# A change to a kernel

A Trainium2 kernel in Tile for eight cores. Each change is traced through the code before it is run; then its result is given, and at the end why.

## The inputs

From the reference program:

~~~python
kernel_name = 'mk_decoder_postln_d1_seqx_r8_69216d'
~~~

The reference program's inputs, by name, type and shape, before any split over the cores:

~~~text
x: bfloat16 [2, 256, 256]
ctx_2048: bfloat16 [2, 512, 256]
L0_attn_W_q: bfloat16 [256, 256]
L0_attn_W_kv: bfloat16 [256, 256]
L0_attn_W_o: bfloat16 [256, 256]
L0_xattn_wq: bfloat16 [256, 2048]
L0_xattn_wk: bfloat16 [256, 512]
L0_xattn_wv: bfloat16 [256, 512]
L0_xattn_wo: bfloat16 [2048, 256]
L0_xattn_wk_ctx: bfloat16 [256, 512]
L0_xattn_wv_ctx: bfloat16 [256, 512]
L0_xattn_q_norm_w: bfloat16 [128]
L0_xattn_k_norm_w: bfloat16 [128]
L0_ffn_w_gate: bfloat16 [1024, 256]
L0_ffn_w_up: bfloat16 [1024, 256]
L0_ffn_w_down: bfloat16 [256, 1024]
~~~

## The kernel

This version passes the check below. Parts that the changes do not touch are left out, as marked.

~~~python
import numpy as np
import ml_dtypes
from concourse import mybir
import concourse.bass as bass
BF = mybir.dt.bfloat16
F32 = mybir.dt.float32
U16 = mybir.dt.uint16
I32 = mybir.dt.int32
AF = mybir.ActivationFunctionType
ALU = mybir.AluOpType
AX = mybir.AxisListType
GROUPS = [list(range(8))]
NEG = -1.0e30
SAFE = 60.0
def input_shard_spec():
    g = ("core_a", "core_b")
    r = ("core_a", "core_b", "hbm")
    return {
        "x": ("hbm", None, None),
        "ctx_2048": ("hbm", None, None),
        "L0_xattn_wq": (None, g),
        "L0_xattn_wk": (None, g),
# ... lines 23 to 42 left out
    ft = np.zeros((128, 192))
# ... lines 44 to 49 left out
        ft[c, fa] = ua.T
        ft[c, fb] = ub.T
# ... lines 52 to 57 left out
    ident = np.eye(128)
    ones = np.ones((128, 128))
    tri = np.triu(ones)
    c1 = np.concatenate([ident, ft], 1)
    cen = np.eye(256) - 1.0 / 256
    cen = cen.reshape(2, 128, 256).transpose(1, 0, 2).reshape(128, 512)
    c1b = np.concatenate([tri, ones, bo, gd[0].T, gd[1].T], 1)
# ... lines 65 to 71 left out
    blk = np.zeros((128, 128))
# ... lines 73 to 77 left out
def _quant(nc, pool, x, o, nr, mfrac, maxn, tag, spread, eng=None, am=None):
    v = nc.vector
    eng = eng or v
    kk = 1.5 * 2.0 ** 7 * 2.0 ** -mfrac
    lim = maxn / 4
    P, w = x.shape
    mk = lambda s, nm: pool.tile(s, BF, name=f"{nm}{tag}")
    cb = lambda z: z.rearrange("p (r c b) -> p r c b", r=nr, b=4)
    bc = lambda z: z.rearrange("p (r b c) -> p r b c", r=nr, b=4)
    blocks = lambda z: cb(z).rearrange("p r c b -> p r b c") if spread else bc(z)
    if am is None:
        am = mk([P, nr, 4], "am")
        first = lambda lo=0, hi=nr: v.tensor_reduce(out=am[:, lo:hi], in_=blocks(x)[:, lo:hi], axis=AX.X, op=ALU.max, apply_absolute_value=True)
    else:
        first = None
    pw, iv, xn, ex, t = mk([P, nr, 4], "pw"), mk([P, nr, 4], "iv"), mk([P, w], "xn"), mk([P, w], "ex"), mk([P, w], "tq")
    def scaled(dst, src, z, dst_spread):
        if spread:
            return eng.tensor_tensor(out=cb(dst), in0=cb(src), in1=z[:].unsqueeze(2).broadcast_to([P, nr, 32, 4]), op=ALU.mult)
        d = cb(dst).rearrange("p r c b -> p r b c") if dst_spread else bc(dst)
        return eng.tensor_tensor(out=d, in0=bc(src), in1=z[:].unsqueeze(3).broadcast_to([P, nr, 4, 32]), op=ALU.mult)
    u = lambda z: z[:].bitcast(U16)
    return dict(
        am=first,
        pw=lambda: v.tensor_scalar(out=u(pw), in0=u(am), scalar1=0x7F80, scalar2=None, op0=ALU.bitwise_and),
        iv=lambda: v.tensor_scalar(out=u(iv), in0=u(pw), scalar1=-1.0, scalar2=float(0x7F00), op0=ALU.mult, op1=ALU.add),
        xn=lambda: scaled(xn[:], x, iv, False),
        cl=lambda: v.tensor_scalar(out=xn[:], in0=xn[:], scalar1=lim, scalar2=-lim, op0=ALU.min, op1=ALU.max),
        mk=lambda: v.tensor_scalar(out=u(ex), in0=u(xn), scalar1=0x7F80, scalar2=None, op0=ALU.bitwise_and),
        mx=lambda: v.tensor_scalar(out=ex[:], in0=ex[:], scalar1=0.25, scalar2=kk, op0=ALU.max, op1=ALU.mult),
        ad=lambda: v.tensor_tensor(out=t[:], in0=xn[:], in1=ex[:], op=ALU.add),
        sb=lambda: v.tensor_tensor(out=t[:], in0=t[:], in1=ex[:], op=ALU.subtract),
        ou=lambda: scaled(o, t[:], pw, True),
    )
def kernel(tc, ins, outs):
    nc = tc.nc
    out = outs[0]
    d1, d1b, dc, d2 = (nc.inline_tensor(t, name=f"tab{i}") for i, t in enumerate(_tables()))
    V, S, G, T = nc.vector, nc.scalar, nc.gpsimd, nc.tensor
    ET = mybir.EngineType
    ORDERED = {ET.PE, ET.Activation, ET.DVE}
    I = ins
    with tc.sbuf_pool(name="sb", bufs=1) as sb, tc.sbuf_pool(name="rot", bufs=3) as rot, \
            tc.psum_pool(name="pa", bufs=4) as pa, tc.psum_pool(name="pc", bufs=2) as pcl, tc.psum_pool(name="psc", bufs=2) as psc:
        def st(shape, dt, name):
            return sb.tile(shape, dt, name=name)
        def A(shape, dt, name):
            return pa.tile(shape, dt, name=name, tag="a")
        def C(shape, dt, name):
            return pcl.tile(shape, dt, name=name, tag="c")
        def Q(shape, dt, name):
            return psc.tile(shape, dt, name=name, tag="s")
        def load(eng, shape, src, name):
            t = st(shape, BF, name)
            eng.dma_start(out=t[:], in_=src)
            return t
        kp = lambda ap: ap.rearrange("(k p) d -> p k d", p=128)
        S.preload_act_table_set("natural_log_exp_and_others")
        x_nat = load(nc.sync, [128, 2, 256], kp(I["x"][0]), "x_nat")
        c1 = load(nc.scalar, [128, 320], d1[:, :], "c1")
        wq0 = load(nc.sync, [128, 2, 256], kp(I["L0_attn_W_q"][:, :]), "wq0")
        wkv0 = load(nc.scalar, [128, 2, 256], kp(I["L0_attn_W_kv"][:, :]), "wkv0")
        c1b = load(nc.sync, [128, 640], d1b[:, :], "c1b")
        wo0 = load(nc.gpsimd, [128, 2, 256], kp(I["L0_attn_W_o"][:, :]), "wo0")
        cen = load(nc.sync, [128, 512], dc[:, :], "cen")
        wffn = st([128, 768], BF, "wffn")
        nc.sync.dma_start(out=wffn[:, 0:256], in_=I["L0_ffn_w_gate"][:, :])
        nc.sync.dma_start(out=wffn[:, 256:512], in_=I["L0_ffn_w_up"][:, :])
        ctx = load(nc.gpsimd, [128, 4, 256], kp(I["ctx_2048"][0]), "ctx")
        nc.sync.dma_start(out=wffn[:, 512:768].rearrange("p (k c) -> p k c", k=2), in_=kp(I["L0_ffn_w_down"][:, :]))
        wkvc = st([128, 2, 256], BF, "wkvc")
        nc.sync.dma_start(out=wkvc[:, :, 0:128], in_=kp(I["L0_xattn_wk_ctx"][:, :]))
        nw = st([1, 2, 128], BF, "nw")
        nc.sync.dma_start(out=nw[:, 0, :], in_=I["L0_xattn_q_norm_w"][:].partition_broadcast(1))
        nc.sync.dma_start(out=nw[:, 1, :], in_=I["L0_xattn_k_norm_w"][:].partition_broadcast(1))
        wq = load(nc.gpsimd, [128, 2, 512], kp(I["L0_xattn_wq"][:, :]), "wq")
        c2 = load(nc.sync, [128, 1152], d2[:, :], "c2")
        nc.sync.dma_start(out=wkvc[:, :, 128:256], in_=kp(I["L0_xattn_wv_ctx"][:, :]))
        wkv = st([128, 2, 256], BF, "wkv")
        nc.sync.dma_start(out=wkv[:, :, 0:128], in_=kp(I["L0_xattn_wk"][:, :]))
        nc.sync.dma_start(out=wkv[:, :, 128:256], in_=kp(I["L0_xattn_wv"][:, :]))
        wo = load(nc.sync, [128, 4, 256], kp(I["L0_xattn_wo"][:, :]), "wo")
        ident = c1[:, 0:128]
        ft = c1[:, 128:320]
        tri = c1b[:, 0:128]
        ones = c1b[:, 128:256]
        bones = c1b[:, 256:384]
        gm = (c1b[:, 384:512], c1b[:, 512:640])
        cenv = cen[:].rearrange("p (k c) -> p k c", k=2)
        cosT = c2[:, 0:256]
# ... lines 168 to 172 left out
        blk = c2[:, 1024:1152]
        eps5 = st([128, 1], F32, "eps5")
        V.memset(eps5[:], 1e-5)
        eps6 = st([128, 1], F32, "eps6")
        V.memset(eps6[:], 1e-6)
        va = st([128, 6, 129], BF, "va")
        V.memset(va[:, :, 128:129], 1.0)
        def rsqrt(dst, src, tag, bias=None, scale=1.0, mid=F32):
            l = rot.tile(list(dst.shape), mid, name=f"ln{tag}")
            if bias is None:
                S.activation(out=l[:], in_=src, func=AF.Ln, scale=scale)
            else:
                S.activation(out=l[:], in_=src, func=AF.Ln, bias=bias[0:dst.shape[0], :], scale=scale)
            return S.activation(out=dst, in_=l[:], func=AF.Exp, scale=-0.5)
        tok = lambda t: slice(t * 128, (t + 1) * 128)
        front = tc.manual_schedule(engines=ORDERED)
        front.__enter__()
        xT_p = A([128, 2, 256], BF, "xT_p")
        for k in range(2):
            for t in range(2):
                T.transpose(xT_p[:, k, tok(t)], x_nat[:, t, k * 128:(k + 1) * 128], ident)
        xT = st([128, 2, 256], BF, "xT")
        V.tensor_copy(out=xT[:], in_=xT_p[:])
        wpq = st([128, 2, 256], BF, "wpq")
        wq_p = A([128, 2, 256], F32, "wpq_p")
        for m in range(2):
            for k in range(2):
                T.matmul(wq_p[:, m, k * 128:(k + 1) * 128], lhsT=wq0[:, k, m * 128:(m + 1) * 128], rhs=ft[:, 0:128], start=True, stop=True)
        S.copy(out=wpq[:], in_=wq_p[:])
        wpk = st([128, 2, 384], BF, "wpk")
        for m in range(2):
            w_p = A([128, 384], F32, "wpk_p")
            for k in range(2):
                T.matmul(w_p[:, k * 192:(k + 1) * 192], lhsT=wkv0[:, k, m * 128:(m + 1) * 128], rhs=ft, start=True, stop=True)
            V.tensor_copy(out=wpk[:, m, :], in_=w_p[:])
        kvh = st([128, 2, 2, 192], BF, "kvh")
        ssk = st([128, 2, 2, 8], F32, "ssk")
        rsk1 = st([128, 2, 2, 8], F32, "rsk1")
        rsT = st([128, 2, 256], BF, "rsT")
        q1T = st([128, 2, 2, 128], BF, "q1T")
        prod = st([128, 2, 2, 2, 128], BF, "prod")
        q1_p, kv_p, ssT_p = [], [], []
        def s1_q(t):
            p = A([128, 2, 128], F32, "q1_p")
            q1_p.append(p)
            for o in range(2):
                for k in range(2):
                    T.matmul(p[:, o, :], lhsT=wpq[:, k, o * 128:(o + 1) * 128], rhs=xT[:, k, tok(t)], start=k == 0, stop=k == 1)
        def s1_kv(t):
            p = A([128, 2, 192], F32, "kv1_p")
            kv_p.append(p)
            for k in range(2):
                T.matmul(p[:], lhsT=xT[:, k, tok(t)], rhs=wpk[:, k, :], start=k == 0, stop=k == 1)
        def s1_sqT(t):
            sqT = rot.tile([128, 256], BF, name="sqT")
            S.activation(out=sqT[:], in_=q1_p[t][:].rearrange("p o t -> p (o t)"), func=AF.Square)
            ss = Q([128, 256], F32, "ssT_p")
            ssT_p.append(ss)
            T.matmul(ss[:], lhsT=bones, rhs=sqT[:], start=True, stop=True)
        def s1_sqk(t):
            sq = rot.tile([128, 2, 128], F32, name="sq")
            S.activation(out=sq[:], in_=kv_p[t][:, :, 0:128], func=AF.Square)
            s1_sqs[t] = sq
        s1_sqs = {}
        def s1_red(t):
            V.tensor_reduce(out=ssk[:, t], in_=s1_sqs[t][:].rearrange("p k (a h c) -> p k h a c", a=2, h=8), axis=AX.XY, op=ALU.add)
        def s1_rsk(t):
            rsqrt(rsk1[:, t], ssk[:, t], "s1")
        def s1_rsT(t):
            rsqrt(rsT[:, t], ssT_p[t][:], "qT")
        def s1_norm(t):
            for k in range(2):
                V.tensor_tensor(out=kvh[:, t, k].rearrange("p (a h c) -> p a h c", a=3, h=8),
                                in0=kv_p[t][:, k].rearrange("p (a h c) -> p a h c", a=3, h=8),
                                in1=rsk1[:, t, k].unsqueeze(1).unsqueeze(3).broadcast_to([128, 3, 8, 8]), op=ALU.mult)
        def s1_qn(t):
            V.tensor_tensor(out=q1T[:, t], in0=q1_p[t][:], in1=rsT[:, t].rearrange("p (o t) -> p o t", o=2), op=ALU.mult)
        def s1_scan(t):
            kc = Q([128, 2, 2, 128], F32, "kc_p")
            for j in range(2):
                for k in range(2):
                    c = slice(j * 64, j * 64 + 128)
                    if t == 0:
                        T.matmul(kc[:, j, k, :], lhsT=kvh[:, 0, k, c], rhs=tri, start=True, stop=True)
                    else:
                        T.matmul(kc[:, j, k, :], lhsT=kvh[:, 0, k, c], rhs=ones, start=True, stop=False)
                        T.matmul(kc[:, j, k, :], lhsT=kvh[:, 1, k, c], rhs=tri, start=False, stop=True)
            kcs[t] = kc
        kcs = {}
        def s1_prod(t):
            V.tensor_tensor(out=prod[:, t], in0=kcs[t][:], in1=q1T[:, t].unsqueeze(1).broadcast_to([128, 2, 2, 128]), op=ALU.mult)
        x1T = st([128, 2, 256], BF, "x1T")
        mm = st([128, 2, 2, 256], BF, "mm")
        xc_p = {}
        def s1_res(t):
            p = A([128, 2, 128], F32, "xc_p")
            xc_p[t] = p
            for o in range(2):
                for k in range(2):
                    T.matmul(p[:, o, :], lhsT=cenv[:, k, o * 128:(o + 1) * 128], rhs=xT[:, k, tok(t)], start=(o == 0 and k == 0), stop=False)
        def s1_out(t):
            p = xc_p[t]
            for o in range(2):
                for j in range(2):
                    for k in range(2):
                        T.matmul(p[:, o, :], lhsT=mm[:, j, k, o * 128:(o + 1) * 128], rhs=prod[:, t, j, k, :], start=False, stop=(o == 1 and j == 1 and k == 1))
        def s1_var1(t):
            p = xc_p[t]
            sq = rot.tile([128, 2, 128], BF, name="sqx")
            S.activation(out=sq[:], in_=p[:], func=AF.Square)
            rstd1[t] = sq
        def s1_var2(t):
            sq = rstd1[t]
            v = Q([128, 128], F32, "var_p")
            for o in range(2):
                T.matmul(v[:], lhsT=ones, rhs=sq[:, o, :], start=o == 0, stop=o == 1)
            rstd = rot.tile([128, 128], F32, name="rstd1")
            rsqrt(rstd[:], v[:], "x1", bias=eps5, scale=1.0 / 256)
            rstd1[t] = rstd
        rstd1 = {}
        def s1_apply(t):
            p, rstd = xc_p[t], rstd1[t]
            V.tensor_tensor(out=x1T[:, :, tok(t)], in0=p[:], in1=rstd[:].unsqueeze(1).broadcast_to([128, 2, 128]), op=ALU.mult)
        woT = st([128, 2, 256], BF, "woT")
        def mix1():
            woT_p = C([128, 2, 256], F32, "woT_p")
            for k in range(2):
                for o in range(2):
                    T.matmul(woT_p[:, k, :], lhsT=wo0[:, o, k * 128:(k + 1) * 128], rhs=cenv[:, o, :], start=o == 0, stop=o == 1)
            S.copy(out=woT[:], in_=woT_p[:])
        mps = []
        def mix2():
            for j in range(2):
                m_p = C([128, 2, 256], F32, "mm_p")
                mps.append(m_p)
                for k in range(2):
                    T.matmul(m_p[:, k, :], lhsT=gm[j], rhs=woT[:, k, :], start=True, stop=True)
        def mix3():
            for j in range(2):
                S.copy(out=mm[:, j], in_=mps[j][:])
        kT = st([128, 768], BF, "kT")
        rsk = st([128, 2], F32, "rsk")
        cT = st([128, 2, 512], BF, "cT")
        def ctx_T():
            for k in range(2):
                cp = C([128, 512], BF, "cT_p")
                for t in range(4):
                    T.transpose(cp[:, tok(t)], ctx[:, t, k * 128:(k + 1) * 128], ident)
                cps[k] = cp
        cps = {}
        def ctx_Tc(k):
            V.tensor_copy(out=cT[:, k, :], in_=cps[k][:])
        wcol = st([128, 3], F32, "wcol")
        tabs = st([128, 4, 256], BF, "tabs")
        def norm_tables():
            wc = C([128, 2], F32, "wc_p")
            for j in range(2):
                T.matmul(wc[:, j:j + 1], lhsT=nw[0:1, j, :], rhs=ident[0:1, 0:1], start=True, stop=True)
            V.tensor_copy(out=wcol[:, 0:2], in_=wc[:])
            V.tensor_scalar(out=wcol[:, 2:3], in0=wc[:, 0:1], scalar1=float(128.0 ** -0.5), scalar2=None, op0=ALU.mult)
        def rope_tables():
            for j, w in enumerate((2, 1)):
                G.tensor_scalar(out=tabs[:, 2 * j], in0=cosT, scalar1=wcol[:, w:w + 1], scalar2=1.0, op0=ALU.mult, op1=ALU.mult)
                last = G.tensor_scalar(out=tabs[:, 2 * j + 1], in0=sinT, scalar1=wcol[:, w:w + 1], scalar2=1.0, op0=ALU.mult, op1=ALU.mult)
            return last.ins
        cx = {}
        def ctx_k1a():
            p = C([128, 512], F32, "ck_p")
            for k in range(2):
                T.matmul(p[:], lhsT=wkvc[:, k, 0:128], rhs=cT[:, k, :], start=k == 0, stop=k == 1)
            cx["p"] = p
        def ctx_k1b():
            p = cx["p"]
            sq = st([128, 512], BF, "sqc")
            S.activation(out=sq[:], in_=p[:], func=AF.Square)
            cx.update(p=p, sq=sq)
        def ctx_k2():
            sq = cx["sq"]
            ps = Q([128, 512], F32, "cs_p")
            T.matmul(ps[:], lhsT=ones, rhs=sq[:], start=True, stop=True)
            cx.update(ps=ps)
        def ctx_ln():
            cx["ln"] = st([128, 512], F32, "lnc")
            S.activation(out=cx["ln"][:], in_=cx["ps"][:], func=AF.Ln, bias=eps6[:], scale=1.0 / 128)
        def ctx_exp():
            cx["rs"] = st([128, 512], BF, "rsc")
            S.activation(out=cx["rs"][:], in_=cx["ln"][:], func=AF.Exp, scale=-0.5)
        def ctx_kT():
            V.scalar_tensor_tensor(out=kT[:, 0:512], in0=cx["p"][:], scalar=wcol[:, 1:2], in1=cx["rs"][:], op0=ALU.mult, op1=ALU.mult)
        def ctx_v():
            pv = C([128, 4, 128], F32, "cv_p")
            for t in range(4):
                for k in range(2):
                    T.matmul(pv[:, t, :], lhsT=cT[:, k, tok(t)], rhs=wkvc[:, k, 128:256], start=k == 0, stop=k == 1)
            cx["pv"] = pv
        def ctx_vc():
            V.tensor_copy(out=va[:, 0:4, 0:128], in_=cx["pv"][:])
        flag = st([1, 1], I32, "flag")
        def bound_flag():
            wm = st([1, 2], F32, "wm")
            V.tensor_reduce(out=wm[:], in_=nw[:], axis=AX.X, op=ALU.max, apply_absolute_value=True)
            bound = st([1, 1], F32, "bound")
            V.tensor_tensor(out=bound[:], in0=wm[:, 0:1], in1=wm[:, 1:2], op=ALU.mult)
            V.tensor_scalar(out=flag[:], in0=bound[:], scalar1=float(128.0 ** 0.5), scalar2=SAFE, op0=ALU.mult, op1=ALU.is_gt)
        qT = st([128, 2, 4, 128], BF, "qT")
        oT = st([128, 4, 256], BF, "oT")
        qp, kvp, sqs, rsq, tabq = {}, {}, {}, {}, {}
        bc4 = lambda z: z.unsqueeze(1).broadcast_to([128, 4, 128])
        def proj_q(t):
            p = A([128, 4, 128], F32, "q_p")
            qp[t] = p
            for h in range(4):
                for k in range(2):
                    T.matmul(p[:, h, :], lhsT=wq[:, k, h * 128:(h + 1) * 128], rhs=x1T[:, k, tok(t)], start=k == 0, stop=k == 1)
        def proj_kv(t):
            r = A([128, 4, 128], F32, "kv_p")
            kvp[t] = r
            for k in range(2):
                T.matmul(r[:, 0, :], lhsT=wkv[:, k, 0:128], rhs=x1T[:, k, tok(t)], start=k == 0, stop=k == 1)
            for k in range(2):
                T.matmul(r[:, 1, :], lhsT=x1T[:, k, tok(t)], rhs=wkv[:, k, 128:256], start=k == 0, stop=k == 1)
        def proj_sq(t):
            sq = rot.tile([128, 4, 128], BF, name="sqq")
            S.activation(out=sq[:], in_=qp[t][:], func=AF.Square)
            sk = rot.tile([128, 128], BF, name="sqk")
            S.activation(out=sk[:], in_=kvp[t][:, 0, :], func=AF.Square)
            sqs[t] = (sq, sk)
        def proj_ssq(t):
            ss = (Q if t == 0 else C)([128, 4, 128], F32, "ssq_p")
            T.matmul(ss[:], lhsT=ones, rhs=sqs[t][0][:], start=True, stop=True)
            rsq[t] = ss
        def proj_rs(t):
            rs = rot.tile([128, 512], BF, name="rsq")
            rsqrt(rs[:], rsq[t][:].rearrange("p h t -> p (h t)"), "q", bias=eps6, scale=1.0 / 128)
            rsq[t] = rs
        def proj_rope(t):
            ta = rot.tile([128, 4, 128], BF, name="ta")
            tb = rot.tile([128, 4, 128], BF, name="tb")
            V.tensor_tensor(out=ta[:], in0=qp[t][:], in1=bc4(tabs[:, 0, tok(t)]), op=ALU.mult)
            V.tensor_tensor(out=tb[:], in0=qp[t][:], in1=bc4(tabs[:, 1, tok(t)]), op=ALU.mult)
            tabq[t] = (ta, tb)
        def rope_pe(t):
            ta, tb = tabq[t]
            acc = C([128, 4, 128], F32, "acc_p")
            T.matmul(acc[:], lhsT=ident, rhs=ta[:], start=True, stop=False)
            T.matmul(acc[:], lhsT=perm, rhs=tb[:], start=False, stop=True)
            tabq[t] = acc
        def proj_k(t):
            r = kvp[t]
            ka = rot.tile([128, 128], BF, name="ka")
            kb = rot.tile([128, 128], BF, name="kb")
            V.tensor_tensor(out=ka[:], in0=r[:, 0, :], in1=tabs[:, 2, tok(t)], op=ALU.mult)
            V.tensor_tensor(out=kb[:], in0=r[:, 0, :], in1=tabs[:, 3, tok(t)], op=ALU.mult)
            kab[t] = (ka, kb)
        kab = {}
        def k_pe(t):
            r = kvp[t]
            ka, kb = kab[t]
            T.matmul(r[:, 2, :], lhsT=ident, rhs=ka[:], start=True, stop=False)
            T.matmul(r[:, 2, :], lhsT=perm, rhs=kb[:], start=False, stop=True)
            T.matmul(r[:, 3, 0:1], lhsT=sqs[t][1][:], rhs=ones[:, 0:1], start=True, stop=True)
        def proj_qT(t):
            V.tensor_tensor(out=qT[:, t], in0=tabq[t][:], in1=rsq[t][:].rearrange("p (h t) -> p h t", h=4), op=ALU.mult)
        def proj_kT(t):
            if t == 0:
                S.copy(out=kT[:, 512:640], in_=kvp[t][:, 2, :])
            else:
                V.tensor_copy(out=kT[:, 640:768], in_=kvp[t][:, 2, :])
        def proj_v(t):
            V.tensor_copy(out=va[:, 4 + t, 0:128], in_=kvp[t][:, 1, :])
        def proj_rsk(t):
            rsqrt(rsk[:, t:t + 1], kvp[t][:, 3, 0:1], "k", bias=eps6, scale=1.0 / 128)
        pT = [st([128, 5 + t, 4, 128], BF, f"pT{t}") for t in range(2)]
        ob = {}
        def score(t, c):
            sT = Q([128, 4, 128], F32, "sT")
            diag = c == 4 + t
            if diag:
                T.matmul(sT[:], lhsT=ident, rhs=maskT.unsqueeze(1).broadcast_to([128, 4, 128]), start=True, stop=False)
            T.matmul(sT[:], lhsT=kT[:, c * 128:(c + 1) * 128], rhs=qT[:, t], start=not diag, stop=True)
            S.activation(out=pT[t][:, c], in_=sT[:], func=AF.Exp, scale=rsk[:, c - 4:c - 3] if c >= 4 else 1.0)
        order = ((4, 0, 1, 2, 3), (0, 1, 2, 3, 4, 5))
        def av(t, c):
            first, last = c == order[t][0], c == order[t][-1]
            if first:
                ob[t] = [A([128, 2, 129], F32, "o_p") for _ in range(2)]
            for h in range(4):
                T.matmul(ob[t][h // 2][:, h % 2, :], lhsT=pT[t][:, c, h, :], rhs=va[:, c, :], start=(first and h % 2 == 0), stop=(last and h % 2 == 1))
        ons = {}
        def fin_norm(t):
            on = rot.tile([128, 4, 128], BF, name="on")
            ons[t] = on
            rl = rot.tile([128, 2, 2], F32, name="rl")
            for g in (1, 0):
                V.reciprocal(out=rl[:, g, :], in_=ob[t][g][:, :, 128])
            for g in range(2):
                if g and t:
                    for h in (2, 3):
                        S.activation(out=on[:, h, :], in_=ob[t][1][:, h - 2, 0:128], func=AF.Copy, scale=rl[:, 1, h - 2:h - 1])
                else:
                    V.tensor_tensor(out=on[:, 2 * g:2 * g + 2, :], in0=ob[t][g][:, :, 0:128], in1=rl[:, g, :].unsqueeze(2).broadcast_to([128, 2, 128]), op=ALU.mult)
        def fin_T(t):
            op = C([128, 4, 128], BF, "oT_p")
            for h in range(4):
                T.transpose(op[:, h, :], ons[t][:, h, :], ident)
            if t:
                S.copy(out=oT[:, 2:4, tok(t)], in_=op[:, 2:4])
                V.tensor_copy(out=oT[:, 0:2, tok(t)], in_=op[:, 0:2])
            else:
                V.tensor_copy(out=oT[:, :, tok(t)], in_=op[:])
        send = st([128, 8, 2, 32], BF, "send")
        pp, sent = {}, []
        def wo_res(t):
            pp[t] = [C([128, 128], F32, "wo_p"), A([128, 128], F32, "wo_p")]
            for o in range(2):
                T.matmul(pp[t][o][:], lhsT=qident, rhs=x1T[:, o, tok(t)], start=True, stop=False)
        def wo_out(t):
            for o in range(2):
                for h in range(4):
                    T.matmul(pp[t][o][:], lhsT=wo[:, h, o * 128:(o + 1) * 128], rhs=oT[:, h, tok(t)], start=False, stop=h == 3)
            for o in range(2):
                dst = send[:, :, o, 16 * t:16 * t + 16]
                src = pp[t][o][:].rearrange("p (j s) -> p s j", s=8)
                if o:
                    sent.append(S.copy(out=dst, in_=src))
                else:
                    V.tensor_copy(out=dst, in_=src)
        def warm(n, junk):
            for _ in range(n):
                last = T.matmul(junk[:], lhsT=ident, rhs=c2[:, 0:512], start=True, stop=True)
            return last.ins
        wfq = st([128, 768], BF, "wfq")
        wsend = st([128, 768], BF, "wsend")
        wall = st([128, 8, 768], BF, "wall")
        def weights_T():
            wt = C([128, 768], BF, "wt_p")
            for j in range(6):
                T.transpose(wt[:, j * 128:(j + 1) * 128], wfq[:, j * 128:(j + 1) * 128], ident)
            wts.append(wt)
        wts = []
        def weights_up():
            wt = wts[0]
            V.tensor_copy(out=wsend[:, 0:512].rearrange("p (k c b) -> p k b c", k=4, b=4), in_=wt[:, 0:512].rearrange("p (k b c) -> p k b c", k=4, b=4))
        def weights_down():
            wt = wts[0]
            wd = st([128, 1], F32, "wd")
            V.tensor_reduce(out=wd[:], in_=wt[:, 512:768], axis=AX.X, op=ALU.add)
            V.tensor_scalar(out=wd[:], in0=wd[:], scalar1=-1.0 / 256, scalar2=None, op0=ALU.mult)
            V.tensor_scalar(out=wsend[:, 512:768], in0=wt[:, 512:768], scalar1=wd[:], scalar2=None, op0=ALU.add)
        def centre_wo():
            w, src = 128, wo
            while w:
                dst = st([128, 4, w], F32, f"ws{w}")
                G.tensor_tensor(out=dst[:], in0=src[:, :, 0:w], in1=src[:, :, w:2 * w], op=ALU.add)
                w, src = w // 2, dst
            wm4 = st([128, 4, 1], BF, "wm4")
            G.tensor_scalar(out=wm4[:], in0=src[:], scalar1=1.0 / 256, scalar2=1.0, op0=ALU.mult, op1=ALU.mult)
            G.tensor_tensor(out=wo[:], in0=wo[:], in1=wm4[:].broadcast_to([128, 4, 256]), op=ALU.subtract)
        wqs = _quant(nc, sb, wffn[:], wfq[:], 6, 1, 6.0, "w", False, eng=G)
        s1_q(0)
        s1_kv(0)
        s1_sqT(0)
        s1_sqk(0)
        s1_red(0)
        s1_rsk(0)
        mix1()
        wqs["am"](0, 4)
        s1_rsT(0)
        s1_q(1)
        s1_kv(1)
        s1_norm(0)
        mix2()
        wqs["am"](4, 6)
        wqs["pw"]()
        wqs["iv"]()
        wqs["xn"]()
        s1_qn(0)
        s1_scan(0)
        s1_res(0)
        s1_sqT(1)
        mix3()
        s1_sqk(1)
        s1_prod(0)
        ctx_T()
        ctx_Tc(0)
        ctx_Tc(1)
        s1_red(1)
        s1_out(0)
        s1_var1(0)
        s1_rsk(1)
        norm_tables()
        with tc.issue_after(rope_tables()):
            centre_wo()
        s1_var2(0)
        s1_norm(1)
        ctx_k1a()
        ctx_k1b()
        s1_apply(0)
        wqs["cl"]()
        s1_scan(1)
        s1_rsT(1)
        wqs["mk"]()
        wqs["mx"]()
        proj_q(0)
        proj_kv(0)
        s1_qn(1)
        ctx_k2()
        s1_prod(1)
        proj_sq(0)
        ctx_ln()
        proj_ssq(0)
        s1_res(1)
        s1_out(1)
        proj_rope(0)
        proj_rs(0)
        proj_k(0)
        rope_pe(0)
        k_pe(0)
        ctx_exp()
        proj_qT(0)
        proj_kT(0)
        proj_rsk(0)
        ctx_kT()
        s1_var1(1)
        score(0, 4)
        s1_var2(1)
        score(0, 0)
        s1_apply(1)
        proj_v(0)
        ctx_v()
        ctx_vc()
        score(0, 1)
        proj_q(1)
        proj_kv(1)
        av(0, 4)
        wqs["ad"]()
        wqs["sb"]()
        wqs["ou"]()
        proj_sq(1)
        score(0, 2)
        av(0, 0)
        proj_ssq(1)
        proj_rope(1)
        proj_rs(1)
        score(0, 3)
        av(0, 1)
        proj_k(1)
        rope_pe(1)
        k_pe(1)
        proj_rsk(1)
        proj_qT(1)
        proj_kT(1)
        proj_v(1)
        av(0, 2)
        score(1, 0)
        av(0, 3)
        fin_norm(0)
        score(1, 1)
        weights_T()
        av(1, 0)
        score(1, 2)
        weights_up()
        weights_down()
        av(1, 1)
        score(1, 3)
        fin_T(0)
        bound_flag()
        av(1, 2)
        score(1, 4)
        wo_res(0)
        av(1, 3)
        score(1, 5)
        wo_out(0)
        wo_res(1)
        av(1, 4)
        av(1, 5)
        fin_norm(1)
        junk = Q([128, 512], F32, "junk_p")
        warm(3, junk)
        fin_T(1)
        warm(2, junk)
        wo_out(1)
        front.__exit__(None, None, None)
        with tc.collective(replica_groups=GROUPS, shared_outs=[wall[:]], sems=1) as cc:
            (recv,) = cc.sems
            cc.remote_dma_broadcast_einops(wall[:], wsend[:], remote_sem=recv, repeat="R p f -> S p R f")
            cc.wait_inc(recv, 16, acquire=[wall[:]])
        _, (unsafe,) = nc.values_load_multi_w_load_instructions(
            flag[:], engines=[ET.PE, ET.Activation, ET.DVE, ET.Pool, ET.SP],
            min_val=0, max_val=1, skip_runtime_bounds_check_because="the flag is the result of a comparison")
        with tc.If(unsafe != 0):
            kn = st([128, 768], BF, "kn")
            V.tensor_copy(out=kn[:, 0:512], in_=kT[:, 0:512])
            for c in (4, 5):
                tp = C([128, 128], BF, "kn_p")
                T.transpose(tp[:], kT[:, c * 128:(c + 1) * 128], ident)
                kr = rot.tile([128, 128], BF, name="kr")
# ... lines 670 to 673 left out
            for t in range(2):
                nk = 5 + t
                for h in range(4):
# ... lines 677 to 683 left out
                    m2 = rot.tile([128, 2], F32, name="m2")
                    V.tensor_reduce(out=m2[:, 0:1], in_=sc0[:], axis=AX.X, op=ALU.max)
                    V.tensor_reduce(out=m2[:, 1:2], in_=sc1[:, 0:n1], axis=AX.X, op=ALU.max)
                    nm = rot.tile([128, 1], F32, name="nm")
                    V.tensor_reduce(out=nm[:], in_=m2[:], axis=AX.X, op=ALU.max, negate=True)
                    pr = rot.tile([128, 768], BF, name="pr")
                    l2 = rot.tile([128, 2], F32, name="l2")
                    S.activation(out=pr[:, 0:512], in_=sc0[:], func=AF.Exp, bias=nm[:], accum_out=l2[:, 0:1])
                    S.activation(out=pr[:, 512:512 + n1], in_=sc1[:, 0:n1], func=AF.Exp, bias=nm[:], accum_out=l2[:, 1:2])
                    ll = rot.tile([128, 1], F32, name="ll")
                    V.tensor_reduce(out=ll[:], in_=l2[:], axis=AX.X, op=ALU.add)
                    rl = rot.tile([128, 1], F32, name="rl2")
# ... lines 696 to 700 left out
                    p2 = rot.tile([128, 768], BF, name="p2")
# ... lines 702 to 709 left out
        got = st([128, 2, 8, 32], BF, "got")
        with tc.collective(replica_groups=GROUPS, shared_outs=[got[:]], sems=1) as cc:
            (recv,) = cc.sems
            cc.remote_dma_broadcast_einops(got[:], send[:], remote_sem=recv, rearrange="R p S o j -> S p o R j")
            cc.wait_inc(recv, 16, acquire=[got[:]])
        back = tc.manual_schedule(engines=ORDERED)
        back.__enter__()
        junk_p = Q([128, 512], F32, "junk_p")
        def inv_std(src, tag):
            junk = rot.tile([64, 256], BF, name=f"junk{tag}")
            ss = rot.tile([64, 1], F32, name=f"ss{tag}")
            S.activation(out=junk[:], in_=src, func=AF.Square, accum_out=ss[:])
            rstd = rot.tile([64, 1], F32, name=f"rstd{tag}")
            S.activation(out=rstd[:], in_=ss[:], func=AF.Abs_reciprocal_sqrt, bias=eps5[0:64, :], scale=1.0 / 256)
            return rstd
        mark = st([1, 16], BF, "mark")
        with tc.issue_after(S.copy(out=mark[:], in_=send[0:1, 7, 1, 16:32]).ins):
            S.preload_act_table_set("abs_reciprocal_sqrt_and_small")
        warm(4, junk_p)
        pxs = [A([64, 256], F32, "x2_p") for _ in range(2)]
        for px in pxs:
            for o in range(2):
                for r in range(4):
                    T.matmul(px[:, o * 128:(o + 1) * 128], lhsT=got[:, o, 2 * r:2 * r + 2, :].rearrange("p r j -> p (r j)"), rhs=blk, start=r == 0, stop=r == 3)
        warm(10, junk_p)
        amr = st([64, 2, 4], F32, "amr")
        V.tensor_reduce(out=amr[:], in_=px[:].rearrange("p (r c b) -> p r b c", r=2, b=4), axis=AX.X, op=ALU.max, apply_absolute_value=True)
        rstd = inv_std(pxs[0][:], "2")
        x2 = st([64, 256], BF, "x2")
        xq = st([64, 256], BF, "xq")
        amx = st([64, 2, 4], BF, "amx")
        half = lambda z, k: z[:, k * 128:(k + 1) * 128]
        qx = [_quant(nc, sb, half(x2, k), half(xq, k), 1, 3, 7.5, f"x{k}", True, am=amx[:, k:k + 1, :]) for k in range(2)]
        V.tensor_scalar(out=amx[:], in0=amr[:], scalar1=rstd[:], scalar2=None, op0=ALU.mult)
        S.activation(out=half(x2, 1), in_=half(pxs[0], 1), func=AF.Copy, scale=rstd[:])
        S.preload_act_table_set("silu_and_others")
        V.tensor_scalar(out=half(x2, 0), in0=half(px, 0), scalar1=rstd[:], scalar2=None, op0=ALU.mult)
        for z in ("pw", "iv", "xn", "cl", "mk", "mx", "ad", "sb", "ou"):
            for k in range(2):
                qx[k][z]()
        xqT = st([128, 2, 64], BF, "xqT")
        xqp = C([128, 2, 64], BF, "xqT_p")
        py = C([64, 256], F32, "y_p")
        for k in range(2):
            T.transpose(xqp[:, k, :], half(xq, k), ident[0:64, 0:64])
        V.tensor_copy(out=xqT[:, 0, :], in_=xqp[:, 0, :])
        S.copy(out=xqT[:, 1, :], in_=xqp[:, 1, :])
# ... lines 757 to 783 left out
        S.copy(out=hT[:, 0], in_=hp[0][:])
        V.tensor_copy(out=hT[:, 1], in_=hp[1][:])
# ... lines 786 to 789 left out
        rstd = inv_std(py[:], "3")
        x3 = st([64, 256], BF, "x3")
        V.tensor_scalar(out=x3[:], in0=py[:], scalar1=rstd[:], scalar2=None, op0=ALU.mult)
# ... lines 793 to 802 left out
~~~

## The check

Each version is built for the chip and then run in the instruction-level simulator with its race detector on. The run must end, and the outputs must be finite and agree with the reference within bounds. A version can fail by a data race, a semaphore race, a deadlock, NaN or inf, wrong values, a read of memory that it has not written, or a refusal by the build. The simulator fills memory that was never written with NaN and refuses most reads of bytes that still belong to an earlier tile. Tile gives a tile its slot at its first write; tiles of one tag take their slots in the order in which the code first writes them, while other ready work may be reordered; a deadlock over slots is found when the kernel is built.

## Change 1, to the kernel above

~~~diff
--- before.py
+++ after.py
@@ -118,7 +118,7 @@
     ORDERED = {ET.PE, ET.Activation, ET.DVE}
     I = ins
     with tc.sbuf_pool(name="sb", bufs=1) as sb, tc.sbuf_pool(name="rot", bufs=3) as rot, \
-            tc.psum_pool(name="pa", bufs=4) as pa, tc.psum_pool(name="pc", bufs=2) as pcl, tc.psum_pool(name="psc", bufs=2) as psc:
+            tc.psum_pool(name="pa", bufs=4) as pa, tc.psum_pool(name="pc", bufs=1) as pcl, tc.psum_pool(name="psc", bufs=3) as psc:
         def st(shape, dt, name):
             return sb.tile(shape, dt, name=name)
         def A(shape, dt, name):
@@ -132,30 +132,30 @@
             eng.dma_start(out=t[:], in_=src)
             return t
         kp = lambda ap: ap.rearrange("(k p) d -> p k d", p=128)
-        S.preload_act_table_set("natural_log_exp_and_others")
+        S.preload_act_table_set("abs_reciprocal_sqrt_and_small")
         x_nat = load(nc.sync, [128, 2, 256], kp(I["x"][0]), "x_nat")
-        c1 = load(nc.scalar, [128, 320], d1[:, :], "c1")
+        c1 = load(nc.sync, [128, 320], d1[:, :], "c1")
+        wkv0 = load(nc.sync, [128, 2, 256], kp(I["L0_attn_W_kv"][:, :]), "wkv0")
         wq0 = load(nc.sync, [128, 2, 256], kp(I["L0_attn_W_q"][:, :]), "wq0")
-        wkv0 = load(nc.scalar, [128, 2, 256], kp(I["L0_attn_W_kv"][:, :]), "wkv0")
-        c1b = load(nc.sync, [128, 640], d1b[:, :], "c1b")
         wo0 = load(nc.gpsimd, [128, 2, 256], kp(I["L0_attn_W_o"][:, :]), "wo0")
         cen = load(nc.sync, [128, 512], dc[:, :], "cen")
+        c1b = load(nc.sync, [128, 640], d1b[:, :], "c1b")
         wffn = st([128, 768], BF, "wffn")
         nc.sync.dma_start(out=wffn[:, 0:256], in_=I["L0_ffn_w_gate"][:, :])
         nc.sync.dma_start(out=wffn[:, 256:512], in_=I["L0_ffn_w_up"][:, :])
-        ctx = load(nc.gpsimd, [128, 4, 256], kp(I["ctx_2048"][0]), "ctx")
         nc.sync.dma_start(out=wffn[:, 512:768].rearrange("p (k c) -> p k c", k=2), in_=kp(I["L0_ffn_w_down"][:, :]))
-        wkvc = st([128, 2, 256], BF, "wkvc")
-        nc.sync.dma_start(out=wkvc[:, :, 0:128], in_=kp(I["L0_xattn_wk_ctx"][:, :]))
         nw = st([1, 2, 128], BF, "nw")
         nc.sync.dma_start(out=nw[:, 0, :], in_=I["L0_xattn_q_norm_w"][:].partition_broadcast(1))
         nc.sync.dma_start(out=nw[:, 1, :], in_=I["L0_xattn_k_norm_w"][:].partition_broadcast(1))
-        wq = load(nc.gpsimd, [128, 2, 512], kp(I["L0_xattn_wq"][:, :]), "wq")
         c2 = load(nc.sync, [128, 1152], d2[:, :], "c2")
-        nc.sync.dma_start(out=wkvc[:, :, 128:256], in_=kp(I["L0_xattn_wv_ctx"][:, :]))
+        ctx = load(nc.sync, [128, 4, 256], kp(I["ctx_2048"][0]), "ctx")
+        wkvc = st([128, 2, 256], BF, "wkvc")
+        nc.sync.dma_start(out=wkvc[:, :, 0:128], in_=kp(I["L0_xattn_wk_ctx"][:, :]))
+        wq = load(nc.sync, [128, 2, 512], kp(I["L0_xattn_wq"][:, :]), "wq")
         wkv = st([128, 2, 256], BF, "wkv")
         nc.sync.dma_start(out=wkv[:, :, 0:128], in_=kp(I["L0_xattn_wk"][:, :]))
         nc.sync.dma_start(out=wkv[:, :, 128:256], in_=kp(I["L0_xattn_wv"][:, :]))
+        nc.sync.dma_start(out=wkvc[:, :, 128:256], in_=kp(I["L0_xattn_wv_ctx"][:, :]))
         wo = load(nc.sync, [128, 4, 256], kp(I["L0_xattn_wo"][:, :]), "wo")
         ident = c1[:, 0:128]
         ft = c1[:, 128:320]
@@ -184,27 +184,41 @@
             else:
                 S.activation(out=l[:], in_=src, func=AF.Ln, bias=bias[0:dst.shape[0], :], scale=scale)
             return S.activation(out=dst, in_=l[:], func=AF.Exp, scale=-0.5)
+        def arsqrt(dst, src, bias=None, scale=1.0):
+            if bias is None:
+                return S.activation(out=dst, in_=src, func=AF.Abs_reciprocal_sqrt, scale=scale)
+            return S.activation(out=dst, in_=src, func=AF.Abs_reciprocal_sqrt, bias=bias[0:dst.shape[0], :], scale=scale)
         tok = lambda t: slice(t * 128, (t + 1) * 128)
         front = tc.manual_schedule(engines=ORDERED)
         front.__enter__()
+        zero = st([128, 512], BF, "zero")
+        V.memset(zero[:], 0.0)
+        def spin(n, width=512):
+            z = Q([128, 512], F32, "spin_p")
+            for _ in range(n):
+                T.matmul(z[:, 0:width], lhsT=zero[:, 0:128], rhs=zero[:, 0:width], start=True, stop=True)
+        spin(5)
         xT_p = A([128, 2, 256], BF, "xT_p")
         for k in range(2):
             for t in range(2):
                 T.transpose(xT_p[:, k, tok(t)], x_nat[:, t, k * 128:(k + 1) * 128], ident)
         xT = st([128, 2, 256], BF, "xT")
         V.tensor_copy(out=xT[:], in_=xT_p[:])
+        wpk = st([128, 2, 384], BF, "wpk")
+        for m in range(2):
+            w_p = A([128, 384], F32, "wpk_p")
+            for k in range(2):
+                T.matmul(w_p[:, k * 192:(k + 1) * 192], lhsT=wkv0[:, k, m * 128:(m + 1) * 128], rhs=ft, start=True, stop=True)
+            if m:
+                V.tensor_copy(out=wpk[:, m, :], in_=w_p[:])
+            else:
+                S.copy(out=wpk[:, m, :], in_=w_p[:])
         wpq = st([128, 2, 256], BF, "wpq")
         wq_p = A([128, 2, 256], F32, "wpq_p")
         for m in range(2):
             for k in range(2):
                 T.matmul(wq_p[:, m, k * 128:(k + 1) * 128], lhsT=wq0[:, k, m * 128:(m + 1) * 128], rhs=ft[:, 0:128], start=True, stop=True)
         S.copy(out=wpq[:], in_=wq_p[:])
-        wpk = st([128, 2, 384], BF, "wpk")
-        for m in range(2):
-            w_p = A([128, 384], F32, "wpk_p")
-            for k in range(2):
-                T.matmul(w_p[:, k * 192:(k + 1) * 192], lhsT=wkv0[:, k, m * 128:(m + 1) * 128], rhs=ft, start=True, stop=True)
-            V.tensor_copy(out=wpk[:, m, :], in_=w_p[:])
         kvh = st([128, 2, 2, 192], BF, "kvh")
         ssk = st([128, 2, 2, 8], F32, "ssk")
         rsk1 = st([128, 2, 2, 8], F32, "rsk1")
@@ -237,9 +251,9 @@
         def s1_red(t):
             V.tensor_reduce(out=ssk[:, t], in_=s1_sqs[t][:].rearrange("p k (a h c) -> p k h a c", a=2, h=8), axis=AX.XY, op=ALU.add)
         def s1_rsk(t):
-            rsqrt(rsk1[:, t], ssk[:, t], "s1")
+            arsqrt(rsk1[:, t], ssk[:, t])
         def s1_rsT(t):
-            rsqrt(rsT[:, t], ssT_p[t][:], "qT")
+            arsqrt(rsT[:, t], ssT_p[t][:])
         def s1_norm(t):
             for k in range(2):
                 V.tensor_tensor(out=kvh[:, t, k].rearrange("p (a h c) -> p a h c", a=3, h=8),
@@ -287,7 +301,7 @@
             for o in range(2):
                 T.matmul(v[:], lhsT=ones, rhs=sq[:, o, :], start=o == 0, stop=o == 1)
             rstd = rot.tile([128, 128], F32, name="rstd1")
-            rsqrt(rstd[:], v[:], "x1", bias=eps5, scale=1.0 / 256)
+            arsqrt(rstd[:], v[:], bias=eps5, scale=1.0 / 256)
             rstd1[t] = rstd
         rstd1 = {}
         def s1_apply(t):
@@ -299,26 +313,27 @@
             for k in range(2):
                 for o in range(2):
                     T.matmul(woT_p[:, k, :], lhsT=wo0[:, o, k * 128:(k + 1) * 128], rhs=cenv[:, o, :], start=o == 0, stop=o == 1)
-            S.copy(out=woT[:], in_=woT_p[:])
+            woTs.append(woT_p)
+        woTs = []
+        def mix1b():
+            S.copy(out=woT[:], in_=woTs[0][:])
         mps = []
-        def mix2():
-            for j in range(2):
-                m_p = C([128, 2, 256], F32, "mm_p")
-                mps.append(m_p)
-                for k in range(2):
-                    T.matmul(m_p[:, k, :], lhsT=gm[j], rhs=woT[:, k, :], start=True, stop=True)
+        def mix2(j):
+            m_p = (Q if j else C)([128, 2, 256], F32, "mm_p")
+            mps.append(m_p)
+            for k in range(2):
+                T.matmul(m_p[:, k, :], lhsT=gm[j], rhs=woT[:, k, :], start=True, stop=True)
         def mix3():
             for j in range(2):
                 S.copy(out=mm[:, j], in_=mps[j][:])
         kT = st([128, 768], BF, "kT")
         rsk = st([128, 2], F32, "rsk")
         cT = st([128, 2, 512], BF, "cT")
-        def ctx_T():
-            for k in range(2):
-                cp = C([128, 512], BF, "cT_p")
-                for t in range(4):
-                    T.transpose(cp[:, tok(t)], ctx[:, t, k * 128:(k + 1) * 128], ident)
-                cps[k] = cp
+        def ctx_T(k):
+            cp = C([128, 512], BF, "cT_p")
+            for t in range(4):
+                T.transpose(cp[:, tok(t)], ctx[:, t, k * 128:(k + 1) * 128], ident)
+            cps[k] = cp
         cps = {}
         def ctx_Tc(k):
             V.tensor_copy(out=cT[:, k, :], in_=cps[k][:])
@@ -351,12 +366,9 @@
             ps = Q([128, 512], F32, "cs_p")
             T.matmul(ps[:], lhsT=ones, rhs=sq[:], start=True, stop=True)
             cx.update(ps=ps)
-        def ctx_ln():
-            cx["ln"] = st([128, 512], F32, "lnc")
-            S.activation(out=cx["ln"][:], in_=cx["ps"][:], func=AF.Ln, bias=eps6[:], scale=1.0 / 128)
-        def ctx_exp():
+        def ctx_rs():
             cx["rs"] = st([128, 512], BF, "rsc")
-            S.activation(out=cx["rs"][:], in_=cx["ln"][:], func=AF.Exp, scale=-0.5)
+            arsqrt(cx["rs"][:], cx["ps"][:], bias=eps6, scale=1.0 / 128)
         def ctx_kT():
             V.scalar_tensor_tensor(out=kT[:, 0:512], in0=cx["p"][:], scalar=wcol[:, 1:2], in1=cx["rs"][:], op0=ALU.mult, op1=ALU.mult)
         def ctx_v():
@@ -403,7 +415,11 @@
             rsq[t] = ss
         def proj_rs(t):
             rs = rot.tile([128, 512], BF, name="rsq")
-            rsqrt(rs[:], rsq[t][:].rearrange("p h t -> p (h t)"), "q", bias=eps6, scale=1.0 / 128)
+            src = rsq[t][:].rearrange("p h t -> p (h t)")
+            if t:
+                rsqrt(rs[:], src, "q", bias=eps6, scale=1.0 / 128)
+            else:
+                arsqrt(rs[:], src, bias=eps6, scale=1.0 / 128)
             rsq[t] = rs
         def proj_rope(t):
             ta = rot.tile([128, 4, 128], BF, name="ta")
@@ -413,7 +429,7 @@
             tabq[t] = (ta, tb)
         def rope_pe(t):
             ta, tb = tabq[t]
-            acc = C([128, 4, 128], F32, "acc_p")
+            acc = (C if t else Q)([128, 4, 128], F32, "acc_p")
             T.matmul(acc[:], lhsT=ident, rhs=ta[:], start=True, stop=False)
             T.matmul(acc[:], lhsT=perm, rhs=tb[:], start=False, stop=True)
             tabq[t] = acc
@@ -430,18 +446,19 @@
             ka, kb = kab[t]
             T.matmul(r[:, 2, :], lhsT=ident, rhs=ka[:], start=True, stop=False)
             T.matmul(r[:, 2, :], lhsT=perm, rhs=kb[:], start=False, stop=True)
-            T.matmul(r[:, 3, 0:1], lhsT=sqs[t][1][:], rhs=ones[:, 0:1], start=True, stop=True)
+        def k_ss(t):
+            T.matmul(kvp[t][:, 3, 0:1], lhsT=sqs[t][1][:], rhs=ones[:, 0:1], start=True, stop=True)
         def proj_qT(t):
             V.tensor_tensor(out=qT[:, t], in0=tabq[t][:], in1=rsq[t][:].rearrange("p (h t) -> p h t", h=4), op=ALU.mult)
         def proj_kT(t):
-            if t == 0:
-                S.copy(out=kT[:, 512:640], in_=kvp[t][:, 2, :])
-            else:
-                V.tensor_copy(out=kT[:, 640:768], in_=kvp[t][:, 2, :])
+            V.tensor_copy(out=kT[:, 512 + 128 * t:640 + 128 * t], in_=kvp[t][:, 2, :])
         def proj_v(t):
             V.tensor_copy(out=va[:, 4 + t, 0:128], in_=kvp[t][:, 1, :])
         def proj_rsk(t):
-            rsqrt(rsk[:, t:t + 1], kvp[t][:, 3, 0:1], "k", bias=eps6, scale=1.0 / 128)
+            if t:
+                rsqrt(rsk[:, t:t + 1], kvp[t][:, 3, 0:1], "k", bias=eps6, scale=1.0 / 128)
+            else:
+                arsqrt(rsk[:, t:t + 1], kvp[t][:, 3, 0:1], bias=eps6, scale=1.0 / 128)
         pT = [st([128, 5 + t, 4, 128], BF, f"pT{t}") for t in range(2)]
         ob = {}
         def score(t, c):
@@ -472,14 +489,10 @@
                 else:
                     V.tensor_tensor(out=on[:, 2 * g:2 * g + 2, :], in0=ob[t][g][:, :, 0:128], in1=rl[:, g, :].unsqueeze(2).broadcast_to([128, 2, 128]), op=ALU.mult)
         def fin_T(t):
-            op = C([128, 4, 128], BF, "oT_p")
+            op = (Q if t else C)([128, 4, 128], BF, "oT_p")
             for h in range(4):
                 T.transpose(op[:, h, :], ons[t][:, h, :], ident)
-            if t:
-                S.copy(out=oT[:, 2:4, tok(t)], in_=op[:, 2:4])
-                V.tensor_copy(out=oT[:, 0:2, tok(t)], in_=op[:, 0:2])
-            else:
-                V.tensor_copy(out=oT[:, :, tok(t)], in_=op[:])
+            V.tensor_copy(out=oT[:, :, tok(t)], in_=op[:])
         send = st([128, 8, 2, 32], BF, "send")
         pp, sent = {}, []
         def wo_res(t):
@@ -529,89 +542,91 @@
             G.tensor_scalar(out=wm4[:], in0=src[:], scalar1=1.0 / 256, scalar2=1.0, op0=ALU.mult, op1=ALU.mult)
             G.tensor_tensor(out=wo[:], in0=wo[:], in1=wm4[:].broadcast_to([128, 4, 256]), op=ALU.subtract)
         wqs = _quant(nc, sb, wffn[:], wfq[:], 6, 1, 6.0, "w", False, eng=G)
+        spin(1)
+        s1_kv(0)
+        wqs["am"](0, 4)
         s1_q(0)
-        s1_kv(0)
+        norm_tables()
+        rope = rope_tables()
+        s1_sqk(0)
+        mix1()
         s1_sqT(0)
-        s1_sqk(0)
         s1_red(0)
         s1_rsk(0)
-        mix1()
-        wqs["am"](0, 4)
+        mix1b()
         s1_rsT(0)
+        s1_kv(1)
         s1_q(1)
-        s1_kv(1)
         s1_norm(0)
-        mix2()
-        wqs["am"](4, 6)
-        wqs["pw"]()
-        wqs["iv"]()
-        wqs["xn"]()
         s1_qn(0)
+        mix2(0)
         s1_scan(0)
+        mix2(1)
         s1_res(0)
+        mix3()
+        s1_prod(0)
+        s1_sqk(1)
         s1_sqT(1)
-        mix3()
-        s1_sqk(1)
-        s1_prod(0)
-        ctx_T()
+        ctx_T(0)
+        s1_out(0)
         ctx_Tc(0)
+        s1_red(1)
+        s1_var1(0)
+        ctx_T(1)
+        s1_rsk(1)
+        s1_var2(0)
         ctx_Tc(1)
-        s1_red(1)
-        s1_out(0)
-        s1_var1(0)
-        s1_rsk(1)
-        norm_tables()
-        with tc.issue_after(rope_tables()):
-            centre_wo()
-        s1_var2(0)
         s1_norm(1)
+        s1_scan(1)
+        s1_apply(0)
         ctx_k1a()
+        s1_rsT(1)
         ctx_k1b()
-        s1_apply(0)
-        wqs["cl"]()
-        s1_scan(1)
-        s1_rsT(1)
-        wqs["mk"]()
-        wqs["mx"]()
+        s1_qn(1)
         proj_q(0)
         proj_kv(0)
-        s1_qn(1)
+        s1_prod(1)
         ctx_k2()
-        s1_prod(1)
         proj_sq(0)
-        ctx_ln()
+        proj_rope(0)
+        ctx_rs()
         proj_ssq(0)
+        k_ss(0)
         s1_res(1)
         s1_out(1)
-        proj_rope(0)
         proj_rs(0)
         proj_k(0)
+        s1_var1(1)
         rope_pe(0)
         k_pe(0)
-        ctx_exp()
+        s1_var2(1)
+        proj_rsk(0)
+        S.preload_act_table_set("natural_log_exp_and_others")
         proj_qT(0)
         proj_kT(0)
-        proj_rsk(0)
+        score(0, 4)
         ctx_kT()
-        s1_var1(1)
-        score(0, 4)
-        s1_var2(1)
+        s1_apply(1)
         score(0, 0)
-        s1_apply(1)
         proj_v(0)
         ctx_v()
         ctx_vc()
         score(0, 1)
         proj_q(1)
         proj_kv(1)
+        wqs["am"](4, 6)
+        wqs["pw"]()
+        wqs["iv"]()
+        with tc.issue_after(rope):
+            xnw = wqs["xn"]()
+        with tc.issue_after(xnw.ins):
+            centre_wo()
         av(0, 4)
-        wqs["ad"]()
-        wqs["sb"]()
-        wqs["ou"]()
         proj_sq(1)
         score(0, 2)
         av(0, 0)
         proj_ssq(1)
+        k_ss(1)
         proj_rope(1)
         proj_rs(1)
         score(0, 3)
@@ -625,17 +640,23 @@
         proj_v(1)
         av(0, 2)
         score(1, 0)
+        wqs["cl"]()
+        wqs["mk"]()
+        wqs["mx"]()
+        wqs["ad"]()
+        wqs["sb"]()
+        wqs["ou"]()
         av(0, 3)
         fin_norm(0)
         score(1, 1)
-        weights_T()
         av(1, 0)
         score(1, 2)
-        weights_up()
-        weights_down()
         av(1, 1)
         score(1, 3)
         fin_T(0)
+        weights_T()
+        weights_up()
+        weights_down()
         bound_flag()
         av(1, 2)
         score(1, 4)
@@ -643,9 +664,9 @@
         av(1, 3)
         score(1, 5)
         wo_out(0)
-        wo_res(1)
         av(1, 4)
         av(1, 5)
+        wo_res(1)
         fin_norm(1)
         junk = Q([128, 512], F32, "junk_p")
         warm(3, junk)
@@ -726,24 +747,26 @@
         with tc.issue_after(S.copy(out=mark[:], in_=send[0:1, 7, 1, 16:32]).ins):
             S.preload_act_table_set("abs_reciprocal_sqrt_and_small")
         warm(4, junk_p)
-        pxs = [A([64, 256], F32, "x2_p") for _ in range(2)]
-        for px in pxs:
+        pxa = A([64, 256], F32, "x2_p")
+        pxd = [A([64, 128], F32, "x2_p") for _ in range(2)]
+        for dst in ([pxa[:, 0:128], pxa[:, 128:256]], [pxd[0][:], pxd[1][:]]):
             for o in range(2):
                 for r in range(4):
-                    T.matmul(px[:, o * 128:(o + 1) * 128], lhsT=got[:, o, 2 * r:2 * r + 2, :].rearrange("p r j -> p (r j)"), rhs=blk, start=r == 0, stop=r == 3)
+                    T.matmul(dst[o], lhsT=got[:, o, 2 * r:2 * r + 2, :].rearrange("p r j -> p (r j)"), rhs=blk, start=r == 0, stop=r == 3)
         warm(10, junk_p)
         amr = st([64, 2, 4], F32, "amr")
-        V.tensor_reduce(out=amr[:], in_=px[:].rearrange("p (r c b) -> p r b c", r=2, b=4), axis=AX.X, op=ALU.max, apply_absolute_value=True)
-        rstd = inv_std(pxs[0][:], "2")
+        for o in range(2):
+            V.tensor_reduce(out=amr[:, o], in_=pxd[o][:].rearrange("p (c b) -> p b c", b=4), axis=AX.X, op=ALU.max, apply_absolute_value=True)
+        rstd = inv_std(pxa[:], "2")
         x2 = st([64, 256], BF, "x2")
         xq = st([64, 256], BF, "xq")
         amx = st([64, 2, 4], BF, "amx")
         half = lambda z, k: z[:, k * 128:(k + 1) * 128]
         qx = [_quant(nc, sb, half(x2, k), half(xq, k), 1, 3, 7.5, f"x{k}", True, am=amx[:, k:k + 1, :]) for k in range(2)]
         V.tensor_scalar(out=amx[:], in0=amr[:], scalar1=rstd[:], scalar2=None, op0=ALU.mult)
-        S.activation(out=half(x2, 1), in_=half(pxs[0], 1), func=AF.Copy, scale=rstd[:])
+        S.activation(out=half(x2, 1), in_=half(pxa, 1), func=AF.Copy, scale=rstd[:])
         S.preload_act_table_set("silu_and_others")
-        V.tensor_scalar(out=half(x2, 0), in0=half(px, 0), scalar1=rstd[:], scalar2=None, op0=ALU.mult)
+        V.tensor_scalar(out=half(x2, 0), in0=pxd[0][:], scalar1=rstd[:], scalar2=None, op0=ALU.mult)
         for z in ("pw", "iv", "xn", "cl", "mk", "mx", "ad", "sb", "ou"):
             for k in range(2):
                 qx[k][z]()
~~~

### Trace

1. Hunks in order.
 - Pools: `pc` goes 2→1 and `psc` 2→3, with `pa` 4.
 - Loads: all but `wo0` move to `nc.sync` and are reordered; the first ACT table changes.
 - `arsqrt`, `zero` and `spin` are new; `wpk` is built before `wpq`.
 - `s1_rsk`, `s1_rsT`, `s1_var2`, `ctx_rs`, `proj_rs(0)` and `proj_rsk(0)` use `arsqrt`.
 - `mix1` is split; `mix2(j)` uses C, then Q; `ctx_T(k)` is split.
 - `rope_pe(0)` and `fin_T(1)` use Q; `k_ss` leaves `k_pe`; `proj_kT` and `fin_T` copy on VectorE.
 - The schedule is reordered; Pool work is chained by `issue_after`.
 - Back part: `pxs` becomes `pxa` [64,256] plus two `pxd` [64,128].

2. PSUM space. 4+1+3 = 8 banks, the 8 banks per partition that the Trainium skill's PSUM page gives. The largest tiles fill 2048 B: `mm_p` is 2·256·4 and `kc_p` is 2·2·128·4. `wt_p` is 768·2 = 1536 B. All fit one bank.

3. Is there a cycle over the single C slot? PE, ACT and DVE keep code order, so it is enough that each tile's last reader stands before the next C write.
 - `wc_p`: two VectorE reads inside `norm_tables`, before `mix1`.
 - `woT_p`: freed by `mix1b`, before `mix2(0)`.
 - `mm_p` of j=0: freed by `mix3`, before `ctx_T(0)`.
 - `cT_p` 0: freed by `ctx_Tc(0)` before `ctx_T(1)`; `cT_p` 1 by `ctx_Tc(1)` before `ctx_k1a`.
 - `ck_p`: held until `ctx_kT()`. In between, `proj_ssq(0)` and `rope_pe(0)` take Q (`(Q if t == 0 else C)`, `(C if t else Q)`), so no second C is wanted.
 - `cv_p`: freed by `ctx_vc`, before `proj_ssq(1)`; that one is freed by `proj_rs(1)` before `rope_pe(1)`; `acc_p` by `proj_qT(1)` before `fin_T(0)`.
 - `oT_p` is copied inside `fin_T(0)`; `wt_p` ends at `weights_down`; `wo_p` 0 ends at `wo_out(0)`; `wo_res(1)` follows.
 The printed front part has no cycle on C.

4. Q with three slots. `spin_p` has no reader and ends with its own matmuls. `ssT_p` 0 ends at `s1_rsT(0)`. Then `kc_p` 0 and `mm_p` 1 are live: two. After `mix3` and `s1_prod(0)`, `ssT_p` 1 lives with `var_p`, then with `kc_p` 1: two. `s1_rsT(1)` and `s1_prod(1)` free those before `ctx_k2`. `cs_p` ends at `ctx_rs` before `proj_ssq(0)`; that ends at `proj_rs(0)`; `acc_p` and `var_p` 1 make two. `proj_qT(0)` precedes `score(0, 4)`. Each later `sT` is freed by its own exp. At the tail `junk` and the `oT_p` of `fin_T(1)` are two. Peak two.

5. A with four slots. The first four tiles are `xT_p`, two `wpk_p` and `wpq_p`, each copied before `s1_kv(0)`. Then kv0, q0, kv1, q1 fill four exactly. `s1_norm(0)` and `s1_qn(0)` stand before `s1_res(0)`, so `xc_p` 0 makes three. `s1_norm(1)`, `s1_apply(0)` and `s1_qn(1)` precede `proj_q(0)`; then q_p, kv_p, `xc_p` 1 are three. `proj_rope(0)`, `s1_apply(1)` and `proj_v(0)` precede `proj_q(1)`; with `av(0, 4)` opening two `o_p` the count is four. `fin_norm(0)` and `proj_v(1)` precede `av(1, 0)`, and the `wo_p` adds one to two. Fits. In the back part `x2_p` is three of four.

6. Does moving `k_ss` damage a sum in the kv bank? Its `start=True` clears bits for the whole 2 KiB bank, not data, by the Trainium skill's PSUM page. The groups for `r[:, 0]` and `r[:, 1]` are complete by then, and the `r[:, 2]` pair opens and closes inside `k_pe` with nothing in the same bank between. `sqs[t][1]` comes from `proj_sq(t)`, earlier for t=0 and t=1. `r[:, 3, 0:1]` is written before `proj_rsk`. No loss.

7. Other accumulations. `s1_res(0)` starts once and `s1_out(0)` adds after; only other tiles' banks are written between. `wo_res(1)` starts with `start=True, stop=False` and `wo_out(1)` adds, with `junk` and `oT_p` in other banks. In the back, `pxa` runs o=0 for four r, then o=1; the second start clears bits of a finished half only.

8. ACT tables. From the top to `proj_rsk(0)` the functions are Copy, Square and `Abs_reciprocal_sqrt`; the last `arsqrt` calls, `s1_var2(1)` and `proj_rsk(0)`, stand before the preload of `natural_log_exp_and_others`. After it come Exp, Square, Ln in `proj_rs(1)` and `proj_rsk(1)`, and Copy. ACT keeps code order. The skill also says that a compiler pass puts a load before every activation that needs one. Could the new function change values? `scale` and `bias` equal those formerly given to Ln, and Exp(-0.5·Ln) is the same 1/sqrt. A zero sum gives infinity either way. The Trainium skill does not give this function's error, but `inv_std` already uses it.

9. First writers. `zero` is memset before `spin(5)` reads it, full [128,512]. `woTs` and `mps` are filled before reading; `mps[0]` is C and `mps[1]` Q in call order. `q1_p` and `kv_p` are appended 0 then 1 still. `wkvc[:, :, 128:256]` is loaded last but first read in `ctx_v`, and Tile tracks that DMA. `kT` columns: 512+128t to 640+128t give 512:640 and 640:768, as before.

10. Pool chain. `rope_tables()` returns `last.ins`. `wqs["xn"]()` goes through `scaled`, which returns the instruction, so `xnw.ins` exists. Could Pool and VectorE wait on each other? `xn` needs `iv`, earlier on VectorE; `cl` waits for `xn`; `ou` needs `sb`. `centre_wo` needs `xn` issued, `wo` loaded, and nothing of VectorE's later stages. `weights_T` waits for `ou`, `wo_out(0)` for `centre_wo`. No edge returns. All Pool operands are SBUF, so the ban on PSUM holds.

11. Back part shapes. `amr[:, o]` is [64,4]; `pxd[o]` as `p b c` is [64,4,32] reduced over c, equal to the old r=o slice. `half(pxa, 1)` and `pxd[0]` carry the same sums as before. `xqp` and `py` are both C, one slot: `xqp` is written by the transposes and read by the two `xqT` copies, while `py` gets its slot only at its first write, in left-out lines. The other C uses of lines 670–709 and 757–783 are also left out and not guessed at.

12. Weighing. The riskiest new access is the single C bank while `ck_p` is held from `ctx_k1a` to `ctx_kT`; `acc = (C if t else Q)(...)` and `proj_ssq`'s Q for t=0 close it. What remains is a slot cycle in unseen lines. A pass is the forecast.

Verdict before the run: it passes the check (chance of passing: 82 in 100).

### Result

The version passed the check.

## Why change 1 passed

A near version deadlocked:

~~~text
concourse.bass_interp.DeadlockException: Deadlock detected!
Tile wc_p_235 (needed by I-236, InstMatmult from kernel.py::345) is waiting for a slot of tag 'c' of pool 'pc' (bufs=1); all of that tag's slots are held by woT_p_224.
If the tiles on a line above must be live at the same time, raise bufs= for their tag or give some of them another tag.
Core 0, ins I-237, InstMatmult from kernel.py::345 deadlocked waiting for instruction I-236, InstMatmult from kernel.py::345 to start in instruction I-237
Core 0, ins I-238, InstTensorCopy from kernel.py::346 deadlocked waiting for instruction I-237, InstMatmult from kernel.py::345 to complete in instruction I-238
[cut]
~~~

From that version to this one:

~~~diff
--- before.py
+++ after.py
@@ -547,9 +547,9 @@
         wqs["am"](0, 4)
         s1_q(0)
-        mix1()
-        s1_sqk(0)
-        s1_sqT(0)
         norm_tables()
         rope = rope_tables()
+        s1_sqk(0)
+        mix1()
+        s1_sqT(0)
         s1_red(0)
         s1_rsk(0)
~~~

The place most easily broken is the single slot of tag `c`, when `pc` has `bufs=1`. `norm_tables()` writes `wc_p` and reads it back at once, in two VectorE instructions. `mix1()` writes `woT_p`, but its reader `S.copy(out=woT[:], in_=woTs[0][:])` stands much later, in `mix1b()`. What keeps this right is that `norm_tables()` stands before `mix1()`.

The near version calls `mix1()` first. The message says that `wc_p_235` waits for the slot held by `woT_p_224`, and that I-238, the copy of `wc_p`, waits for I-237. The code closes the rest of the circle. `mix1b()` follows `s1_rsk(0)` on ScalarE; `s1_rsk(0)` needs `s1_red(0)`; and `s1_red(0)` follows the `wc_p` copies on VectorE, because `ORDERED` keeps the code order there. The message's `[cut]` hides those later links; they are read from the printed code. In the passing order `wc_p` gives up the slot without needing anything of `woT_p`.

The deciding rule comes from the message and the code: a one-slot tag needs the earlier tile's last reader to be reachable without the next tile's write.

On a chip. No chip run of this version is shown, and a pass in the simulator leaves that open.

The trace in hindsight. The forecast was right, by step 3, which walked the C tiles of the printed front part and set `wc_p`'s reads "before `mix1`" and `woT_p`'s release before `mix2(0)`. Step 12 named `ck_p` as the riskiest; the near run shows the `wc_p` and `woT_p` order to be just as tight, and step 3 had covered it.

Step 9 is false in "is loaded last": the load of `wo` follows that of `wkvc[:, :, 128:256]`, which is only the last part of `wkvc`. Its conclusion stands.

Step 8's "A zero sum gives infinity either way" is a guess that no skill page supports. Step 11 rests on left-out lines for `py` and the other C tiles; the pass settles that doubt for the build. The peaks in steps 4 and 5 recount as two and four. Step 5's three for `q_p`, `kv_p` and `xc_p` 1 is one too many in code order: `proj_rope(0)`, the last reader of `q_p`, stands before `s1_res(1)`. The peak is unchanged. Step 1's "all but `wo0` move to `nc.sync`" is also too wide: only `c1`, `wkv0`, `ctx` and `wq` change queue, and the other loads were on `nc.sync` already.

To carry over. When a PSUM tag is cut to one slot in a manual schedule, list each tile's write and its last reader in code order on every ordered engine, and check that no other tile of the tag is written between them.
